# A change to a kernel

A Trainium2 kernel in raw Bass for eight cores. Each change is traced through the code before it is run; then its result is given, and at the end why.

## The inputs

From the reference program:

~~~python
kernel_name = 'mk_xattn_ffn_d1_seqx_r4_6da7fd'
~~~

The reference program's inputs, by name, type and shape, before any split over the cores:

~~~text
x: float32 [16, 256, 512]
ctx_2048: float32 [16, 256, 512]
mask_Bx1x2048_fk1: float32 [16, 1, 512]
L0_xattn_Wq: float32 [256, 256]
L0_xattn_bq: float32 [256]
L0_xattn_Wk: float32 [256, 256]
L0_xattn_bk: float32 [256]
L0_xattn_Wv: float32 [256, 256]
L0_xattn_bv: float32 [256]
L0_ffn_lut: float32 [16]
L0_ffn_gate_idx: int32 [1376, 512]
L0_ffn_up_idx: int32 [1376, 512]
L0_ffn_down_idx: int32 [512, 1376]
~~~

## The kernel

This version passes the check below. Parts that the changes do not touch are left out, as marked.

~~~python
import math
from contextlib import ExitStack
import concourse.bass as bass
from concourse import mybir
ALU = mybir.AluOpType
ACT = mybir.ActivationFunctionType
X = mybir.AxisListType.X
F32 = mybir.dt.float32
F16 = mybir.dt.float16
BF16 = mybir.dt.bfloat16
F32R = mybir.dt.float32r
I32 = mybir.dt.int32
U32 = mybir.dt.uint32
U16 = mybir.dt.uint16
F8 = mybir.dt.float8e4
P = 128
CORES = 8
BATCHES, C, T = 16, 256, 512
B = BATCHES // CORES
H, D = 16, 16
INTER, LUT = 1376, 16
KT = T // P
IT = -(-INTER // P)
ILAST = INTER - (IT - 1) * P
GATE0, UP0, DOWN0 = 0, KT * INTER, 2 * KT * INTER
WCOLS = DOWN0 + IT * T
Q = 32
LQ = LUT // 4
GROUP = 512
GROUPS = -(-WCOLS // GROUP)
LOOKS = 2 * GROUPS
REPS = 2
WIDE = 2 * GROUP
IDXS = 3
FIRST_GROUPS = 6
NEG = 1.0e6
LN2 = math.log(2.0)
EPS = 1e-5
SLOTS = 3
QPART = (0, 0, 1)
KPART = (1, 0, 0)
SEL2, SEL1, MSEL = 8, 528, 1056
SEL_AT = {"q": (SEL2, SEL1 - 4), "k": (SEL2 - 2, SEL1)}
WARM = 32
EXTRA = 3
MASKS = 4
QMASK = (0, 0, 1, 1)
KMASK = (0, 1, 0, 1)
MAXROW = 4 * 14 + EXTRA
HIGH = 0xFFFFF000
NEAREST = 1.0 + 2.0 ** -12
DW = D + 1
GT = C
NG = B * C // GT
GTT = GT // P
GATHER = 16 * 5
STEPS = 16
PAIRS = 2
TURNS = PAIRS * STEPS
QTURNS = TURNS // 4
LEAD = 11
RINGS = 2
FIRST_STEPS = ((8,), (9,), (10, 11), (12, 13), (14, 15))
NEXT_JOBS = {4: "v", 7: "q", 9: "k", 19: "v", 23: "q", 25: "k"}
MAX_TURNS = (5, 13, 21, 29)
LOOK_TURN = [1 + n * (B * TURNS - 3) // (LOOKS - 1) for n in range(LOOKS)]
def first_entries():
    steps = [("step", 0, n) for n in range(QTURNS)]
    stacks = [(name, 0, s) for s in range(2) for name in ("ks", "qs")]
    return [("mask", 0, 0), ("k", 0, 0), ("q", 0, 0)] + stacks[0:2] + steps + [("max", 0, 0)] + stacks[2:4]
def entries_of(b, m):
    last = b == B - 1
    made = []
    if b == 0 and m < len(FIRST_STEPS):
        made += [("step", b, n) for n in FIRST_STEPS[m]]
    elif m + LEAD < TURNS:
        made.append(("step", b, m + LEAD))
    elif not last:
        made.append(("step", b + 1, m + LEAD - TURNS))
    if m in MAX_TURNS and not (last and m == MAX_TURNS[-1]):
        s = MAX_TURNS.index(m) + 1
        made.append(("max", b + s // 4, s % 4))
    if m in NEXT_JOBS and not last:
        made.append((NEXT_JOBS[m], b + 1, m // (TURNS // 2)))
    return made
FIRST = first_entries()
HELD = [("k", 0, 1), ("q", 0, 1), ("v", 0, 0), ("v", 0, 1)]
RING = FIRST + [e for b in range(B) for m in range(TURNS) for e in entries_of(b, m)]
PLACE = {e: i for i, e in enumerate(RING)}
BY_ACT = [e for e in RING if e[0] in ("ks", "qs")]
BY_DVE = [e for e in RING if e[0] not in ("ks", "qs")]
def looks_at(b, m):
    return [n for n in range(LOOKS) if LOOK_TURN[n] == b * TURNS + m]
def group_width(k):
    return min(GROUP, WCOLS - k * GROUP)
def hot_turn(k, t):
    return LOOK_TURN[2 * k - 3] + 1 + t if k > 1 else t
def spread_turn(j):
    return hot_turn(2 * j - 3, 1) + 1
def words_turn(k):
    return spread_turn(k // 2) - 2 + k % 2
def wait(eng, sem, value):
    if value > 0:
        eng.wait_ge(sem, value)
def settle(eng, sem):
    eng.sem_inc(sem, 1)
def batches(body):
    for b in range(B):
        body(b, b % 2, last=b == B - 1)
def build(nc, x, ctx, mask, wq, bq, wk, bk, wv, bv, lut, idx, out):
    xmid = nc.dram_tensor("xmid", [B, C, T], F32, kind="Internal").ap()
    mask_rows = nc.dram_tensor("mask_rows", [B, 2, 2 * D, T], F32, kind="Internal").ap()
    den_rows = nc.dram_tensor("den_rows", [2, H // 2, T], F32, kind="Internal").ap()
    with ExitStack() as keep:
        w = keep.enter_context(nc.sbuf_tensor("w", [P, 2, WCOLS], F16))
        scales = keep.enter_context(nc.sbuf_tensor("scales", [P, 4], F32))
        ident16 = keep.enter_context(nc.sbuf_tensor("ident16", [P, P], F16))
# ... lines 118 to 120 left out
def layer(nc, st, x, ctx, mask, wq, bq, wk, bk, wv, bv, lut, idx, xmid, mask_rows, den_rows,
          w, scales, ident16, out):
    def sb(name, shape, dt=F32):
        return st.enter_context(nc.sbuf_tensor(name, shape, dt))
    def sb_in(some, name, shape, dt=F32):
        return some.enter_context(nc.sbuf_tensor(name, shape, dt))
    def sem(name):
        return st.enter_context(nc.semaphore(name))
# ... lines 129 to 179 left out
    xg = sb("xg", [P, 2, GTT, T])
    xs = sb("xs", [P, 2, T])
    xh = sb("xh", [P, GTT, 2, T], F16)
    xt = sb("xt", [P, 2, 2, KT, GT], F16)
# ... lines 184 to 190 left out
    ht = sb("ht", [P, IT, 2, GT], F16)
    res = sb("res", [P, 2, T])
# ... lines 193 to 195 left out
    with ExitStack() as some:
        ps_s = some.enter_context(nc.psum_tensor("ps_s", [P, 2 * RINGS, 512], F32))
        ps_j = some.enter_context(nc.psum_tensor("ps_j", [P, 512], F32))
        ps_t = some.enter_context(nc.psum_tensor("ps_t", [P, 2, 512], F32))
        ps_o = some.enter_context(nc.psum_tensor("ps_o", [P, 512], F32))
    ps_x = st.enter_context(nc.psum_tensor("ps_x", [P, 2, 1024], F16))
    ps_g = st.enter_context(nc.psum_tensor("ps_g", [P, 2, 512], F32))
    ps_u = st.enter_context(nc.psum_tensor("ps_u", [P, 2, 512], F32))
    ps_d = st.enter_context(nc.psum_tensor("ps_d", [P, 2, 512], F32))
    settled = sem("settled")
# ... lines 206 to 211 left out
    ring_out = sem("ring_out")
# ... lines 213 to 217 left out
    look_out = sem("look_out")
# ... lines 219 to 248 left out
    exp_done = sem("exp_done")
# ... lines 250 to 266 left out
    fdv = sem("f_dv")
    xh_rdy = sem("f_xh_rdy")
    turned = sem("f_turned")
    xt_rdy = sem("f_xt_rdy")
    gate_done = sem("f_gate_done")
    up_done = sem("f_up_done")
    sil_rdy = sem("f_sil_rdy")
    h_rdy = sem("f_h_rdy")
    ht_rdy = sem("f_ht_rdy")
    down_done = sem("f_down_done")
    f_res_rdy = sem("f_res_rdy")
    f_stored = [sem("f_stored0"), sem("f_stored1")]
    def width(i):
        return P if i < IT - 1 else ILAST
    def group_rows(a, n):
        return a[n, :, :].rearrange("(t p) f -> p t f", p=P)
    NSTACK = 16 * 2 * SLOTS
    def by_dma(b, s):
        return b + 1 if s >= 2 else b
    def place_of(e):
        if e in HELD:
            return (ps_t[:, 0, :], ps_t[:, 1, :], ps_j[:], ps_o[:])[HELD.index(e)]
        at = 2 * (PLACE[e] % RINGS)
        return ps_s[:, at:at + 2, :] if e[0] in ("step", "ks", "qs") else ps_s[:, at, :]
    def filled(eng, e):
        if e in HELD:
            eng.wait_ge(hold_done, HELD.index(e) + 1)
        else:
            eng.wait_ge(ring_done, PLACE[e] + 1)
    def drained(eng, e):
        if e in HELD:
            eng.wait_ge(hold_out, HELD.index(e) + 1)
        elif e in BY_ACT:
            eng.wait_ge(ring_act, BY_ACT.index(e) + 1)
        else:
            eng.wait_ge(ring_out, BY_DVE.index(e) + 1)
    def parts_of(name, b, half):
        if (name, b, half) in HELD:
            return {"k": o_sb, "q": rows2}[name]
        return {"k": (k0, kp)[b], "q": (q0, qp)[b]}[name]
    def rows_of(name, b, half):
        return {"k": o_sb, "q": rows2}[name] if (name, b, half) in FIRST else parts_of(name, b, half)
    def spread_words(eng, j):
        n = min(WIDE, WCOLS - j * WIDE)
        eng.wait_ge(words_rdy, min(2 * j + 2, GROUPS))
        wait(eng, hot_rdy, 2 * (j - 1))
        settle(eng, settled)
        for a in range(4):
            eng.dma_start(spread[a:P:4, j % REPS, :, 0:n // 2].bitcast(U16), words[:, j % 2, 0:n]
                          ).then_inc(spread_in[j % REPS], 16)
    def spread_mask(eng, b, s):
        for side, dst in ((0, qs), (1, ks)):
            rows = mask_rows[bass.ds(b, 1), side, :, :].rearrange("o s t -> (o s) t")
            eng.dma_start(dst[EXTRA:P:4, s // 2, 2 * (s % 2):2 * (s % 2) + 2, :],
                          rows.unsqueeze(1).to_broadcast([2 * D, 2, T])).then_inc(mask_set[s], 16)
    def make_words(eng, k):
        j, at = k // 2, k % 2 * GROUP
        n = group_width(k)
        eng.wait_ge(idx_in[k % IDXS], 16 * (k // IDXS + 1))
        if j >= 2 and k % 2 == 0:
            eng.wait_ge(spread_in[j % REPS], 64 * (j // REPS))
        eng.activation(words[:, j % 2, at:at + n], idx_sb[:, k % IDXS, 0:n], ACT.Exp, scale=LN2).then_inc(words_rdy, 1)
    def cut_low(eng, e, cuts):
        low = parts_of(*e)[:, 1, :]
        eng.wait_ge(hi_rdy, cuts + 1)
        eng.tensor_tensor(low.bitcast(F32R) if e in FIRST else low, rows_of(*e)[:, 1, :], rows_of(*e)[:, 0, :],
                          ALU.subtract).then_inc(parts_rdy, 1)
    with nc.Block() as block:
        @block.sync
        def _(sp):
            def load_rows(b):
                sp.dma_start(xn[:], x[bass.ds(b, 1), :, :].rearrange("o (p t) f -> p (o t) f", p=P)
                             ).then_inc(rows_in, 16)
            def load_context(b, par):
                sp.dma_start(cm[:], ctx[bass.ds(b, 1), :, :].rearrange("o (p t) f -> p (o t) f", p=P)
                             ).then_inc(ctx_in, 16)
                sp.dma_start(mb[:, par, :], mask[bass.ds(b, 1), 0, :].to_broadcast([P, T])).then_inc(mb_in, 16)
            def stack(b, s, readers):
                half, g2 = s // 2, s % 2
                for which, name in enumerate("kq" if b == 0 else "qk"):
                    dst, parts = {"q": (qs, QPART), "k": (ks, KPART)}[name]
                    src = parts_of(name, b, half)
                    sp.wait_ge(parts_rdy, b * 4 + 2 * half + which + 1)
                    settle(sp, settled)
                    wait(sp, t_done, readers)
                    for slot in range(SLOTS):
                        sp.dma_start(dst[slot:P:4, half, 2 * g2:2 * g2 + 2, :],
                                     src[64 * g2:64 * g2 + 64, parts[slot], :]).then_inc(stack_in[s], 16)
            def gather(b, s):
                if 4 * b + s == 0:
                    return
                half, g2 = ((s - 1) % 4) // 2, (s - 1) % 2
                sp.wait_ge(o_rdy, b * 4 + s)
                settle(sp, settled)
                wait(sp, res_rdy, b * 2 + (-2, -1, -1, 0)[s])
                for i in range(4):
                    sp.dma_start(num[64 * g2 + 16 * i:64 * g2 + 16 * i + 16, half, :],
                                 o_sb[32 * i:32 * i + 16, g2, :]).then_inc(gathered[g2], 16)
                sp.dma_start(den[32 * g2:32 * g2 + 32, half, :], o_sb[D:P:32, g2, :]).then_inc(gathered[g2], 16)
            def max_rows(n, half, g2):
                drained(sp, ("max", n // 4, n % 4))
                for part in range(2):
                    sp.dma_start(qs[MAXROW + 4 * part:P:64, half, 2 * g2:2 * g2 + 2, :],
                                 mt[:, g2, part, :]).then_inc(max_in, 16)
            load_rows(0)
            load_context(0, 0)
            sp.wait_ge(mparts_rdy, 1)
            sp.wait_ge(blank_out, 16)
            for b in range(B):
                sp.dma_start(mask_rows[b, 1, :, :].rearrange("(h j) t -> h j t", j=D)[:, 14:16, :],
# ... lines 377 to 382 left out
            for j in range(REPS):
                spread_words(sp, j)
            max_rows(0, 0, 0)
            sp.wait_ge(hold_done, 2)
            load_rows(1)
            stack(0, 2, 0)
            sp.wait_ge(hold_done, len(HELD))
            load_context(1, 1)
            def load_group(n):
                sp.wait_ge(stored, (n + 1) * 32)
                settle(sp, settled)
                sp.dma_start(xg[:, n % 2, :, :], group_rows(xmid, n)).then_inc(x_sem[n % 2], 16)
            def body(b, par, last=False):
                for turn in range(TURNS):
                    if turn == 2 * (1 - b):
                        stack(b, 3, b * TURNS)
                    if turn in (2, 10, 18, 26):
                        gather(b, turn // QTURNS)
                    if turn in (6, 14, 22):
                        s = turn // QTURNS + 1
                        max_rows(b * 4 + s, s // 2, s % 2)
                    if turn == 12 and not last:
                        stack(b + 1, 0, b * TURNS + QTURNS)
                    if turn == 17 and not last:
                        stack(b + 1, 1, b * TURNS + 2 * QTURNS)
                    if turn == 24 and last:
                        load_group(0)
                    if turn == 28 and not last:
                        stack(b + 1, 2, b * TURNS + 3 * QTURNS)
                    if turn == 30 and not last:
                        max_rows(b * 4 + 4, 0, 0)
                    for j in range(REPS, -(-GROUPS // 2)):
                        if spread_turn(j) == b * TURNS + turn:
                            spread_words(sp, j)
            batches(body)
            gather(B, 0)
            for n in range(NG):
                if n + 1 < NG:
                    load_group(n + 1)
                for t in range(GTT):
                    sp.wait_ge(f_res_rdy, n * GTT + (t + 1))
                    settle(sp, settled)
                    sp.dma_start(out[n, t * P:(t + 1) * P, :], res[:, t, :]).then_inc(f_stored[t], 16)
            for q in f_stored:
                sp.wait_ge(q, 16 * NG)
        @block.gpsimd
        def _(pool):
            pool.memset(zero[:, 0, :], 0.0).then_inc(blank_rdy, 1)
            pool.wait_ge(ones_set, 1)
            for b in range(B):
                pool.dma_start(num[b:P:32, 0, :], mask[b, :, :].to_broadcast([4, T])).then_inc(mask_in, 16)
            pool.memset(ident[:], 0.0).then_inc(ident_rdy, 1)
            pool.wait_ge(ident_rdy, 1)
            pool.affine_select(out=ident[:], in_=ident[:], compare_op=ALU.not_equal, fill=1.0, base=0,
                               pattern=[[-1, P]], channel_multiplier=1).then_inc(ident_rdy, 1)
            pool.dma_start(mask_sq[:], mask.rearrange("b o (j p) -> (b o j) p", p=P)).then_inc(mask_sq_in, 16)
            pool.memset(sel, 0.0).then_inc(sel_rdy, 1)
            pool.wait_ge(sel_rdy, 1)
            pool.wait_ge(ident_rdy, 2)
            for base, slot in ((SEL2, 0), (SEL2, 1), (SEL1, 0)):
                pool.tensor_copy(sel[:, base:base + 4 * P].rearrange("p (x s c) -> p x s c", s=SLOTS + 1, c=2)[:, :, slot, :].bitcast(F32R),
                                 ident[:].rearrange("p (x c) -> p x c", c=2)).then_inc(sel_rdy, 1)
            slot3 = msel.rearrange("p o (h d s) -> p o h d s", h=2, s=SLOTS + 1)
            for side, rows, row in ((0, slice(0, 2), 0), (0, slice(2, 4), 32), (1, slice(0, 4, 2), 64),
                                    (1, slice(1, 4, 2), 96), (1, slice(14, 16), 2)):
                pool.tensor_copy(slot3[:, side, :, rows, SLOTS].bitcast(F32R),
                                 ident[:, row:row + 1].unsqueeze(2).to_broadcast([P, 2, 2])).then_inc(sel_rdy, 1)
            pool.memset(vt[:, :, :, :, :, D:DW], 1.0).then_inc(ones_rdy, 1)
            def inv_std(b):
                pool.wait_ge(var_rdy, b + 1)
                pool.tensor_tensor(rstd[:], ve[:], mhalf[:], ALU.pow).then_inc(rstd_rdy, 1)
            def load_indices(k):
                wait(pool, words_rdy, k - IDXS + 1)
                pool.dma_start(idx_sb[:, k % IDXS, 0:group_width(k)], idx[:, k * GROUP:k * GROUP + group_width(k)]
                               ).then_inc(idx_in[k % IDXS], 16)
            def indices_at(turn):
                for k in range(FIRST_GROUPS, GROUPS):
                    if words_turn(k) == turn and k + IDXS < GROUPS:
                        load_indices(k + IDXS)
            def mask_values(b, par, half):
                drained(pool, ("v", b, half))
                drained(pool, ("mask", 0, 0))
                pool.tensor_tensor(vt[:, par, half, :, :, 0:D], vt[:, par, half, :, :, 0:D],
                                   mcol[:, b, :].unsqueeze(2).unsqueeze(3).to_broadcast([P, 4, 8, D]), ALU.mult
                                   ).then_inc(v_rdy, 1)
# ... lines 468 to 480 left out
            def send_inverse(b, half):
# ... lines 482 to 484 left out
                pool.dma_start(den_rows[half, :, :].rearrange("h (c t) -> (h c) t", t=64),
                               rden[:, half, :]).then_inc(bounce, 16)
                wait(pool, stored, u * 16)
                if u == 0:
                    for s in (2, 3):
# ... lines 490 to 493 left out
            def spread_inverse(b, half):
                pool.wait_ge(bounce, (b * 2 + half + 1) * 16)
                settle(pool, settled)
                pool.dma_start(rb, den_rows[half, :, :].unsqueeze(1).to_broadcast([8, D, T])
                               ).then_inc(rb_in, 16)
            def store_rows(b, half):
                u = b * 2 + half
                pool.wait_ge(rb_in, (u + 1) * 32)
                for p2 in range(2):
                    pool.wait_ge(gathered[p2], (u + 1) * GATHER)
                pool.tensor_tensor(rb, num[:, half, :], rb, ALU.mult).then_inc(res_rdy, 1)
                pool.wait_ge(res_rdy, u + 1)
                pool.tensor_tensor(xr, xr, rb, ALU.add).then_inc(sum_rdy, 1)
                pool.wait_ge(sum_rdy, u + 1)
                settle(pool, settled)
                pool.dma_start(xmid[bass.ds(b, 1), half * P:(half + 1) * P, :].rearrange("o p f -> (o p) f"),
                               xr).then_inc(stored, 16)
            def f_inv_std(n):
                pool.wait_ge(f_var_rdy, n + 1)
                pool.tensor_tensor(rstd[:], ve[:], mhalf[:], ALU.pow).then_inc(f_rstd_rdy, 1)
            def load_tm(b, par):
                m8 = mask[bass.ds(b, 1), 0, :].rearrange("o (c t) -> o c t", t=64)
                pool.dma_start(tm[:, par, :], m8.to_broadcast([8, 8, 64])).then_inc(tm_in, 16)
            def body(b, par, last=False):
                for turn in range(TURNS):
                    if turn == 0:
                        load_tm(b, par)
                    if turn == 5 and not last:
                        inv_std(b + 1)
                    if turn % QTURNS == 0 and (b > 0 if turn == 0 else not last):
                        s = turn // QTURNS - 1
                        pool.wait_ge(t_done, b * TURNS + turn)
                        settle(pool, settled)
                        spread_mask(pool, b + 1 if turn > 0 else b, s % 4)
                    if b > 0 and turn in (10, 11, 13):
                        (send_inverse, spread_inverse, store_rows)[(10, 11, 13).index(turn)](b - 1, 1)
                    if not last and NEXT_JOBS.get(turn - 1) == "v":
                        mask_values(b + 1, 1 - par, turn // (TURNS // 2))
                    if not last and turn - 2 in NEXT_JOBS and NEXT_JOBS[turn - 2] in "qk":
                        which = "qk".index(NEXT_JOBS[turn - 2])
                        cut_low(pool, ("qk"[which], b + 1, turn // (TURNS // 2)), b * 4 + 4 + 2 * (turn // (TURNS // 2)) + which)
                    if turn in (26, 27, 29):
                        (send_inverse, spread_inverse, store_rows)[(26, 27, 29).index(turn)](b, 0)
                    if turn == 28 and last:
                        f_inv_std(0)
                    indices_at(b * TURNS + turn)
            batches(body)
            send_inverse(B - 1, 1)
            spread_inverse(B - 1, 1)
            store_rows(B - 1, 1)
            pool.wait_ge(stored, 16 * 2 * B)
            for n in range(1, NG):
                f_inv_std(n)
        @block.scalar
        def _(act):
            def raise_part(e):
                rows = rows_of(*e)
                drained(act, e)
                act.activation(rows[:, 0, :], rows[:, 1, :], ACT.Copy, scale=NEAREST).then_inc(raised, 1)
            def take_out(n, p2, before):
                act.wait_ge(pv_done, n * 4 + 4)
                if n == 0:
                    for s in (2, 3):
                        act.wait_ge(stack_in[s], NSTACK)
                wait(act, gathered[p2], before * GATHER)
                act.activation(o_sb[:, p2, :], ps_o[:], ACT.Copy).then_inc(o_rdy, 1)
            def load_weight(name, half):
                w_sb, of = {"q": (wq_sb, wq), "k": (wk_sb, wk)}[name]
                cols = slice(half * P, (half + 1) * P)
                act.dma_start(w_sb[:, :, cols], of[:, cols].rearrange("(p k) o -> p k o", p=P)
                              ).then_inc(weight_in[(name, half)], 16)
            def copy_high(e, cuts):
                act.wait_ge(hi_rdy, cuts + 1)
                act.activation(parts_of(*e)[:, 0, :].bitcast(F32R), rows_of(*e)[:, 0, :], ACT.Copy).then_inc(hi_out, 1)
            def take_stack(e):
                name, _, s = e
                filled(act, e)
                act.activation({"ks": ks, "qs": qs}[name][:, s // 2, 2 * (s % 2):2 * (s % 2) + 2, :].bitcast(F32R),
                               place_of(e), ACT.Copy).then_inc(ring_act, 1)
# ... lines 573 to 584 left out
            def body(b, par, last=False):
                for m in range(TURNS):
                    g, pp = m // PAIRS, m % PAIRS
                    s = g // 4
                    if m % QTURNS == 0 and not (b == 0 and s == 0):
                        take_out(b * 4 + (s - 1), (s - 1) % 2, b * 2 + (-1, 0, 0, 1)[s])
                    act.wait_ge(t_done, b * TURNS + (m + 1))
                    if pp == 0:
                        wait(act, pv_done, b * 16 + (g - 1))
                    act.activation(probs[:, g % 2, 2 * pp:2 * pp + 2, :], ps_t[:], ACT.Exp,
                                   scale=0.25).then_inc(exp_done, 1)
                    for n in looks_at(b, m):
                        act.wait_ge(look_done, n + 1)
                        k, part = n // 2, n % 2
                        act.activation(w[:, part, k * GROUP:k * GROUP + group_width(k)], ps_j[:, 0:group_width(k)],
                                       ACT.Copy).then_inc(look_out, 1)
                    if not last and m - 1 in NEXT_JOBS and NEXT_JOBS[m - 1] in "qk":
                        which = "qk".index(NEXT_JOBS[m - 1])
                        raise_part(("qk"[which], b + 1, m // (TURNS // 2)))
                    for k in range(FIRST_GROUPS, GROUPS):
                        if words_turn(k) == b * TURNS + m:
                            make_words(act, k)
# ... lines 607 to 620 left out
                take_stack(e)
            for k in range(4, FIRST_GROUPS):
                make_words(act, k)
            act.wait_ge(blank_out, 16)
            act.wait_ge(mrow_out, 16 * (2 * MASKS + B))
            batches(body)
            def take_turned(n, par):
                for t in range(GTT):
                    act.wait_ge(turned, n * GTT + (t + 1))
                    act.activation(xt[:, par, :, :, t * P:(t + 1) * P],
                                   ps_x[:, t % 2, :].rearrange("p (a k t) -> p a k t", a=2, k=KT),
                                   ACT.Copy).then_inc(xt_rdy, 1)
            take_turned(0, 0)
            take_out(4 * B - 1, 1, 2 * B - 1)
            def group(n, par, last=False):
                for i in range(IT):
                    w = width(i)
                    act.wait_ge(gate_done, n * IT + (i + 1))
                    wait(act, h_rdy, n * IT + (i - 1))
                    act.activation(sil[0:w, i % 2, :], ps_g[0:w, i % 2, 0:GT], ACT.Silu,
                                   scale=scales[0:w, 0:1]).then_inc(sil_rdy, 1)
                if not last:
                    take_turned(n + 1, 1 - par)
            for n in range(NG):
                group(n, n % 2, last=n == NG - 1)
        @block.vector
        def _(dve):
            links = [0]
            def link(ins):
                links[0] += 1
                ins.then_inc(dv, 1)
                dve.wait_ge(dv, links[0])
            dve.memset(num[:, 0, :], 1.0).then_inc(ones_set, 1)
            dve.memset(mhalf[:], -0.5).then_inc(half_rdy, 1)
            def norm_stats(b):
# ... lines 656 to 662 left out
                link(ins)
                dve.tensor_scalar(ve[:], mv[:, :, 1], EPS, None, ALU.add).then_inc(var_rdy, 1)
            def normalise(b):
                dve.wait_ge(rstd_rdy, b + 1)
                for t in range(2):
                    ins = dve.tensor_scalar(xn[:, t, :], xn[:, t, :], mv[:, t, 0:1], rstd[:, t:t + 1],
                                            ALU.subtract, ALU.mult)
                ins.then_inc(xn_rdy, 1)
            def full(e):
                filled(dve, e)
            def cut_high(e, cuts):
                dve.wait_ge(raised, cuts + 1)
                dve.tensor_scalar(rows_of(*e)[:, 0, :].bitcast(U32), rows_of(*e)[:, 0, :].bitcast(U32), HIGH, None,
                                  ALU.bitwise_and).then_inc(hi_rdy, 1)
            def take_rows(b, par, half, name):
# ... lines 678 to 686 left out
                dve.scalar_tensor_tensor(out=rows_of(*e)[:, 1, :], in0=place_of(e), scalar=bias, in1=mb[:, par, :],
                                         op0=ALU.add, op1=ALU.mult).then_inc(hold_out if e in HELD else ring_out, 1)
            def take_v(b, par, half):
                e = ("v", b, half)
                full(e)
                wait(dve, pv_done, (b - 1) * 16)
                dve.wait_ge(bv_in, 16)
                dve.tensor_tensor(vt[:, par, half, :, :, 0:D],
                                  place_of(e).rearrange("p (j h d) -> p j h d", j=4, d=D),
                                  bv_b[:, half * P:(half + 1) * P].rearrange("p (h d) -> p h d", d=D)
                                  .unsqueeze(1).to_broadcast([P, 4, 8, D]), ALU.add
                                  ).then_inc(hold_out if e in HELD else ring_out, 1)
            def take_max(b, s):
                rows = place_of(("max", b, s))[0:16, 0:P]
                full(("max", b, s))
                wait(dve, max_in, (b * 4 + s - 1) * 32)
                link(dve.tensor_scalar(mt[:, s % 2, 0, :].bitcast(U32), rows.bitcast(U32), 0x80000000, HIGH,
                                       ALU.bitwise_xor, ALU.bitwise_and))
                dve.scalar_tensor_tensor(out=mt[:, s % 2, 1, :], in0=rows, scalar=-1.0, in1=mt[:, s % 2, 0, :],
                                         op0=ALU.mult, op1=ALU.subtract).then_inc(ring_out, 1)
            def maxima(b, n):
                s, col = n // QTURNS, n % QTURNS
                full(("step", b, n))
                dve.tensor_reduce(mx[:, s % 2, col:16:8], place_of(("step", b, n)), X, ALU.max).then_inc(ring_out, 1)
            def hot(k, t):
                n = group_width(k) // 2
# ... lines 713 to 723 left out
            def masked_inverse(b, par, half):
                u = b * 2 + half
                for p2 in range(2):
                    dve.wait_ge(gathered[p2], (u + 1) * GATHER)
                dve.wait_ge(tm_in, (b + 1) * 16)
                link(dve.reciprocal(rden[:, half, :], den[:, half, :]))
                wait(dve, bounce, (u - 1) * 16)
                dve.tensor_tensor(rden[:, half, :], rden[:, half, :], tm[:, par, :], ALU.mult
                                  ).then_inc(rden_rdy, 1)
# ... lines 733 to 748 left out
            def table_parts():
                link(dve.reciprocal(lt[:, 3:4], lt[:, 2:3]))
                link(dve.tensor_scalar(lt[:, 4:5], lt[:, 3:4], 2.0 ** 8, None, ALU.mult))
                link(dve.tensor_scalar(lut_q[:, 0, :], lut_q[:, 0, :], lt[:, 4:5], None, ALU.mult))
                link(dve.tensor_copy(lut16[:], lut_q[:, 0, :]))
                link(dve.tensor_copy(lut_q[:, 1, :], lut16[:]))
                link(dve.tensor_tensor(lut_q[:, 2, :], lut_q[:, 0, :], lut16[:], ALU.subtract))
            def table_unscale():
                link(dve.tensor_scalar(scales[:, 0:1], lt[:, 2:3], 2.0 ** -19, None, ALU.mult))
                link(dve.tensor_scalar(scales[:, 1:2], lt[:, 3:4], 2.0 ** -24, None, ALU.mult))
                link(dve.tensor_scalar(lt[:, 5:6], lt[:, 2:3], lt[:, 2:3], None, ALU.mult))
                link(dve.tensor_scalar(lt[:, 6:7], lt[:, 5:6], lt[:, 2:3], None, ALU.mult))
                link(dve.tensor_scalar(scales[:, 2:3], lt[:, 6:7], 2.0 ** -3, None, ALU.mult))
# ... lines 762 to 770 left out
            def table_diagonals():
                for part in range(2):
                    for t in range(LQ):
                        ins = dve.tensor_scalar(diag[:, part, t, :], eye[:], lut_q[:, 1 + part, t:t + 1],
                                                weight[:, 0:1], ALU.mult, ALU.mult)
                ins.then_inc(diag_rdy, 1)
# ... lines 777 to 792 left out
            dve.tensor_copy(mcol[:].rearrange("p b j -> p (b j)"), place_of(("mask", 0, 0))[:, 0:B * 4]
                            ).then_inc(ring_out, 1)
            normalise(0)
            table_unscale()
# ... lines 797 to 816 left out
            take_v(0, 0, 1)
            def f_norm(n, par):
                dve.wait_ge(x_sem[par], (n // 2 + 1) * 16)
                for t in range(GTT):
                    ins = dve.bn_stats(f_stats[:, t, :], xg[:, par, t, :])
                ins.then_inc(fdv, 1)
                dve.wait_ge(fdv, n * 2 + 1)
                settle(dve, settled)
                for t in range(GTT):
                    ins = dve.bn_aggr(f_mv[:, t, :], f_stats[:, t, :])
                ins.then_inc(fdv, 1)
                dve.wait_ge(fdv, n * 2 + 2)
                dve.tensor_scalar(ve[:], f_mv[:, :, 1], EPS, 2.0 ** -22, ALU.add, ALU.mult).then_inc(f_var_rdy, 1)
            def parts(n, par):
                dve.wait_ge(f_rstd_rdy, n + 1)
                wait(dve, turned, n * GTT)
                for t in range(GTT):
                    dve.tensor_scalar(xs[:, t % 2, :], xg[:, par, t, :], f_mv[:, t, 0:1], rstd[:, t:t + 1],
                                      ALU.subtract, ALU.mult).then_inc(xs_rdy, 1)
                    dve.wait_ge(xs_rdy, n * GTT + (t + 1))
                    dve.tensor_copy(xh[:, t, 0, :], xs[:, t % 2, :]).then_inc(xh_rdy, 1)
                    dve.wait_ge(xh_rdy, (n * GTT + t) * 2 + 1)
                    dve.tensor_tensor(xh[:, t, 1, :], xs[:, t % 2, :], xh[:, t, 0, :], ALU.subtract
                                      ).then_inc(xh_rdy, 1)
            def body(b, par, last=False):
                for m in range(TURNS):
                    for name, of, n in entries_of(b, m):
                        if name == "step":
                            maxima(of, n)
                        elif name == "max":
                            take_max(of, n)
                        elif name == "v":
                            take_v(of, 1 - par, n)
                        else:
                            take_rows(of, 1 - par, n, name)
                    if not last and m - 2 in NEXT_JOBS and NEXT_JOBS[m - 2] in "qk":
                        which = "qk".index(NEXT_JOBS[m - 2])
                        cut_high(("qk"[which], b + 1, m // (TURNS // 2)), 4 * b + 4 + 2 * (m // (TURNS // 2)) + which)
                    for k in range(1, GROUPS):
                        for t in range(2):
                            if hot_turn(k, t) == b * TURNS + m:
                                hot(k, t)
                    if m == 3 and not last:
                        norm_stats(b + 1)
                    if m == 6 and not last:
                        normalise(b + 1)
                    if m == 9 and b > 0:
                        masked_inverse(b - 1, 1 - par, 1)
                    if m == 25:
                        masked_inverse(b, par, 0)
                    if m == 27 and last:
                        f_norm(0, 0)
                    if m == 29 and last:
                        parts(0, 0)
            batches(body)
            masked_inverse(B - 1, 1, 1)
            def group(n, par, last=False):
                for i in range(IT):
                    w = width(i)
                    dve.wait_ge(sil_rdy, n * IT + (i + 1))
                    dve.wait_ge(up_done, n * IT + (i + 1))
                    if i == 0:
                        wait(dve, down_done, n * GTT)
                    dve.scalar_tensor_tensor(out=hf[0:w, i % 2, :], in0=sil[0:w, i % 2, :],
                                             scalar=scales[0:w, 1:2], in1=ps_u[0:w, i % 2, 0:GT],
                                             op0=ALU.mult, op1=ALU.mult).then_inc(h_rdy, 1)
                    dve.wait_ge(h_rdy, n * IT + (i + 1))
                    dve.tensor_copy(ht[0:w, i, 0, :], hf[0:w, i % 2, :]).then_inc(ht_rdy, 1)
                    dve.wait_ge(ht_rdy, (n * IT + i) * 2 + 1)
                    dve.tensor_tensor(ht[0:w, i, 1, :], hf[0:w, i % 2, :], ht[0:w, i, 0, :], ALU.subtract
                                      ).then_inc(ht_rdy, 1)
                if not last:
                    f_norm(n + 1, 1 - par)
                    parts(n + 1, 1 - par)
                for t in range(GTT):
                    dve.wait_ge(down_done, n * GTT + (t + 1))
                    wait(dve, f_stored[t % 2], n * 16)
                    dve.scalar_tensor_tensor(out=res[:, t % 2, :], in0=ps_d[:, t % 2, :],
                                             scalar=scales[:, 2:3], in1=xg[:, par, t, :],
                                             op0=ALU.mult, op1=ALU.add).then_inc(f_res_rdy, 1)
            for n in range(NG):
                group(n, n % 2, last=n == NG - 1)
        @block.tensor
        def _(pe):
            def project(name, b, half):
                ps = place_of((name, b, half))
                cols = slice(half * P, (half + 1) * P)
                pe.wait_ge(wv_in if name == "v" else weight_in[(name, half)], 16)
                if name == "q":
                    pe.wait_ge(xn_rdy, b + 1)
                else:
                    pe.wait_ge(ctx_in, 16 * (b + 1))
                if name == "v":
                    for j in range(4):
                        for t in range(2):
                            ins = pe.matmul(ps[:, j * P:(j + 1) * P], cm[:, t, j * P:(j + 1) * P],
                                            wv_sb[:, t, cols], start=t == 0, stop=t == 1)
                else:
                    w_sb, src = (wq_sb, xn) if name == "q" else (wk_sb, cm)
                    for t in range(2):
                        ins = pe.matmul(ps, w_sb[:, t, cols], src[:, t, :], start=t == 0, stop=t == 1)
                return ins
            def look_up(n):
                k, part = n // 2, n % 2
                wide = group_width(k)
                wait(pe, look_out, n)
                if n == 0:
                    drained(pe, ("v", 0, 0))
                pe.wait_ge(hot_rdy, k + 1)
                for e in range(LQ):
                    for g in range(4):
                        ones = onehot[:, k % 2, e % 2, g, 0:wide // 2].bitcast(F8)
                        ins = pe.matmul(ps_j[Q * g:Q * g + Q, 0:wide], diag[:, part, e, :],
                                        ones[:, e // 2:2 * wide:2], start=e == 0, stop=e == LQ - 1)
                ins.then_inc(look_done, 1)
            def pair_scores(ps, left, right, half, pair, at):
                for hp in range(2):
                    rows = slice(64 * hp, 64 * hp + 64)
                    ins = pe.matmul(ps[:, hp, :], left[rows, half, pair, at:at + P].bitcast(F32R),
                                    right[rows, half, pair, :].bitcast(F32R), start=True, stop=True)
                return ins
# ... lines 938 to 951 left out
            def fill(e):
# ... lines 953 to 975 left out
                ins.then_inc(ring_done, 1)
            def values(b, par, g):
                s, j = g // 4, g % 4
                half, h0 = s // 2, 4 * (s % 2)
                pe.wait_ge(exp_done, b * TURNS + PAIRS * (g + 1))
                if j == 0:
                    wait(pe, o_rdy, b * 4 + s)
                if g % 8 == 0:
                    pe.wait_ge(v_rdy, b * 2 + half + 1)
                if b == 0 and g == 0:
                    drained(pe, ("v", 0, 1))
                    pe.wait_ge(ones_rdy, 1)
                for i in range(4):
                    ins = pe.matmul(ps_o[32 * i:32 * i + DW, :], vt[:, par, half, j, h0 + i, :],
                                    probs[:, g % 2, i, :], start=(j == 0), stop=(j == 3))
                ins.then_inc(pv_done, 1)
            pe.wait_ge(blank_rdy, 1)
            zeros = zero[:, 0, :].bitcast(BF16)
            for _ in range(WARM):
                pe.matmul(ps_j[:], zeros[:, 0:P], zeros[:, 0:T], start=True, stop=True)
            for e in FIRST:
                fill(e)
                if e[0] == "step" and e[2] in (1, 3, 5):
                    held = HELD[e[2] // 2]
                    project(*held).then_inc(hold_done, 1)
            project(*HELD[3]).then_inc(hold_done, 1)
            pe.wait_ge(hold_out, 2)
            pe.wait_ge(diag_rdy, 1)
            def body(b, par, last=False):
                for m in range(TURNS):
                    g, pp = m // PAIRS, m % PAIRS
                    s, j = g // 4, g % 4
                    half, g2 = s // 2, s % 2
                    made = entries_of(b, m)
                    early = b == 0 and m < len(FIRST_STEPS)
                    if m % QTURNS == 0:
                        if not early:
                            for e in made:
                                fill(e)
                        if g > 0:
                            values(b, par, g - 1)
                        elif b > 0:
                            values(b - 1, 1 - par, STEPS - 1)
                        pe.wait_ge(max_in, (b * 4 + (s + 1)) * 32)
                    if m % QTURNS > 0 and not early:
                        for e in made:
                            fill(e)
                    wait(pe, exp_done, b * TURNS + m)
                    pair_scores(ps_t, ks, qs, half, 2 * g2 + pp, j * P).then_inc(t_done, 1)
                    if early:
                        for e in made:
                            fill(e)
                    for n in looks_at(b, m):
                        look_up(n)
                    if pp == 0 and j > 0:
                        values(b, par, g - 1)
            batches(body)
            def turn_rows(n, par):
                for t in range(GTT):
                    pe.wait_ge(xh_rdy, (n * GTT + (t + 1)) * 2)
                    wait(pe, xt_rdy, n * GTT + (t - 1))
                    for part in range(2):
                        for k in range(KT):
                            c = (part * KT + k) * P
                            ins = pe.transpose(ps_x[:, t % 2, c:c + P], xh[:, t, part, k * P:(k + 1) * P],
                                               ident16[:])
                    ins.then_inc(turned, 1)
            pe.wait_ge(ring_out, len(BY_DVE))
            turn_rows(0, 0)
            values(B - 1, 1, STEPS - 1)
            pe.wait_ge(look_out, LOOKS)
            pe.wait_ge(exp_done, B * TURNS)
            def group(n, par, last=False):
                pe.wait_ge(xt_rdy, (n + 1) * GTT)
                for i in range(IT):
                    wide = width(i)
                    for base, ps, done, free in ((GATE0, ps_g, gate_done, sil_rdy), (UP0, ps_u, up_done, h_rdy)):
                        wait(pe, free, n * IT + (i - 1))
                        for k in range(KT):
                            c = base + k * INTER + i * P
                            for wp, part in ((0, 0), (0, 1), (1, 0)):
                                first, end = k == 0 and wp == 0 and part == 0, k == KT - 1 and wp == 1
                                ins = pe.matmul(ps[0:wide, i % 2, 0:GT], w[:, wp, c:c + wide], xt[:, par, part, k, :],
                                                start=first, stop=end)
                        ins.then_inc(done, 1)
                if n == 0:
                    pe.wait_ge(o_rdy, 4 * B)
                pe.wait_ge(ht_rdy, (n + 1) * (2 * IT))
                for t in range(GTT):
                    wait(pe, f_res_rdy, n * GTT + (t - 1))
                    for i in range(IT):
                        wide = width(i)
                        c = DOWN0 + i * T
                        for wp, part in ((0, 0), (1, 0), (0, 1)):
                            ins = pe.matmul(ps_d[:, t % 2, :], ht[0:wide, i, part, t * P:(t + 1) * P],
                                            w[0:wide, wp, c:c + T], start=(i == 0 and wp == 0 and part == 0),
                                            stop=(i == IT - 1 and part == 1))
                    ins.then_inc(down_done, 1)
                    if t == 0 and not last:
                        turn_rows(n + 1, 1 - par)
            for n in range(NG):
                group(n, n % 2, last=n == NG - 1)
def kernel(x, ctx_2048, mask_Bx1x2048_fk1, L0_xattn_Wq, L0_xattn_bq, L0_xattn_Wk, L0_xattn_bk, L0_xattn_Wv,
           L0_xattn_bv, L0_ffn_lut, L0_ffn_gate_idx, L0_ffn_up_idx, L0_ffn_down_idx):
    import numpy as np
    import concourse.bacc as bacc
    from concourse.bass_utils import run_bass_kernel_spmd
    c = np.ascontiguousarray
    a = lambda v: np.asarray(v)
    def tiles(i):
        t = a(i).T
        pad = -t.shape[0] % P
        t = np.pad(t, ((0, pad), (0, 0)))
        return t.reshape(-1, P, t.shape[1]).transpose(1, 0, 2).reshape(P, -1)
    def by_row(v):
        v = a(v)
        return v.reshape(4, 2, 2, D, -1).transpose(0, 2, 3, 1, 4).reshape(v.shape)
    idx = np.concatenate([tiles(L0_ffn_gate_idx), tiles(L0_ffn_up_idx), tiles(L0_ffn_down_idx)], axis=1)
    shared = {
        "wq": c(by_row(L0_xattn_Wq).T), "bq": c(by_row(L0_xattn_bq).reshape(2, P).T),
        "wk": c(by_row(L0_xattn_Wk).T), "bk": c(by_row(L0_xattn_bk).reshape(2, P).T),
        "wv": c(a(L0_xattn_Wv).T), "bv": c(a(L0_xattn_bv).reshape(1, C)),
        "lut": c(a(L0_ffn_lut).reshape(1, LUT)), "idx": c(idx.reshape(4, Q, WCOLS).transpose(1, 0, 2).reshape(P, WCOLS)),
    }
    split = {"x": a(x), "ctx": a(ctx_2048), "mask": a(mask_Bx1x2048_fk1)}
    maps = [{**{n: c(v[B * core:B * core + B]) for n, v in split.items()}, **shared} for core in range(CORES)]
    nc = bacc.Bacc("TRN2", target_bir_lowering=False, num_devices=CORES, dynamic_dma_scratch_size=8192)
    args = [nc.dram_tensor(n, v.shape, mybir.dt.from_np(v.dtype), kind="ExternalInput").ap()
            for n, v in maps[0].items()]
    out = nc.dram_tensor("out", [B, C, T], F32, kind="ExternalOutput").ap()
    build(nc, *args, out)
    r = run_bass_kernel_spmd(nc, maps, core_ids=list(range(CORES)))
    return np.concatenate([r.results[core]["out"] for core in range(CORES)], axis=0)
~~~

## The check

Each version is built for the chip and then run in the instruction-level simulator with its race detector on. The run must end, and the outputs must be finite and agree with the reference within bounds. A version can fail by a data race, a semaphore race, a deadlock, NaN or inf, wrong values, a read of memory that it has not written, or a refusal by the build. The simulator fills memory that was never written with NaN and refuses most reads of bytes that still belong to an earlier tile.

## Change 1, to the kernel above

~~~diff
--- before.py
+++ after.py
@@ -280,6 +280,10 @@
         return P if i < IT - 1 else ILAST
     def group_rows(a, n):
         return a[n, :, :].rearrange("(t p) f -> p t f", p=P)
+    def down_place(t, cols):
+        return ps_g[:, 1, 0:T // 2] if cols.start else ps_d[:, t % 2, cols]
+    def down_columns(n, t):
+        return [slice(0, T)] if (n, t) != (NG - 1, GTT - 1) else [slice(0, T // 2), slice(T // 2, T)]
     NSTACK = 16 * 2 * SLOTS
     def by_dma(b, s):
         return b + 1 if s >= 2 else b
@@ -405,7 +409,7 @@
                         stack(b + 1, 0, b * TURNS + QTURNS)
                     if turn == 17 and not last:
                         stack(b + 1, 1, b * TURNS + 2 * QTURNS)
-                    if turn == 24 and last:
+                    if turn == 18 and last:
                         load_group(0)
                     if turn == 28 and not last:
                         stack(b + 1, 2, b * TURNS + 3 * QTURNS)
@@ -420,11 +424,12 @@
                 if n + 1 < NG:
                     load_group(n + 1)
                 for t in range(GTT):
-                    sp.wait_ge(f_res_rdy, n * GTT + (t + 1))
-                    settle(sp, settled)
-                    sp.dma_start(out[n, t * P:(t + 1) * P, :], res[:, t, :]).then_inc(f_stored[t], 16)
-            for q in f_stored:
-                sp.wait_ge(q, 16 * NG)
+                    for c, cols in enumerate(down_columns(n, t)):
+                        sp.wait_ge(f_res_rdy, n * GTT + (t + 1) + c)
+                        settle(sp, settled)
+                        sp.dma_start(out[n, t * P:(t + 1) * P, cols], res[:, t, cols]).then_inc(f_stored[t], 16)
+            sp.wait_ge(f_stored[0], 16 * NG)
+            sp.wait_ge(f_stored[1], 16 * (NG + 1))
         @block.gpsimd
         def _(pool):
             pool.memset(zero[:, 0, :], 0.0).then_inc(blank_rdy, 1)
@@ -534,7 +539,7 @@
                         cut_low(pool, ("qk"[which], b + 1, turn // (TURNS // 2)), b * 4 + 4 + 2 * (turn // (TURNS // 2)) + which)
                     if turn in (26, 27, 29):
                         (send_inverse, spread_inverse, store_rows)[(26, 27, 29).index(turn)](b, 0)
-                    if turn == 28 and last:
+                    if turn == 24 and last:
                         f_inv_std(0)
                     indices_at(b * TURNS + turn)
             batches(body)
@@ -630,7 +635,6 @@
                     act.activation(xt[:, par, :, :, t * P:(t + 1) * P],
                                    ps_x[:, t % 2, :].rearrange("p (a k t) -> p a k t", a=2, k=KT),
                                    ACT.Copy).then_inc(xt_rdy, 1)
-            take_turned(0, 0)
             take_out(4 * B - 1, 1, 2 * B - 1)
             def group(n, par, last=False):
                 for i in range(IT):
@@ -838,6 +842,11 @@
                     dve.wait_ge(xh_rdy, (n * GTT + t) * 2 + 1)
                     dve.tensor_tensor(xh[:, t, 1, :], xs[:, t % 2, :], xh[:, t, 0, :], ALU.subtract
                                       ).then_inc(xh_rdy, 1)
+            def take_turned(n, par):
+                for t in range(GTT):
+                    dve.wait_ge(turned, n * GTT + (t + 1))
+                    dve.tensor_copy(xt[:, par, :, :, t * P:(t + 1) * P],
+                                    ps_x[:, t % 2, :].rearrange("p (a k t) -> p a k t", a=2, k=KT)).then_inc(xt_rdy, 1)
             def body(b, par, last=False):
                 for m in range(TURNS):
                     for name, of, n in entries_of(b, m):
@@ -864,10 +873,12 @@
                         masked_inverse(b - 1, 1 - par, 1)
                     if m == 25:
                         masked_inverse(b, par, 0)
+                    if m == 23 and last:
+                        f_norm(0, 0)
+                    if m == 24 and last:
+                        parts(0, 0)
                     if m == 27 and last:
-                        f_norm(0, 0)
-                    if m == 29 and last:
-                        parts(0, 0)
+                        take_turned(0, 0)
             batches(body)
             masked_inverse(B - 1, 1, 1)
             def group(n, par, last=False):
@@ -889,11 +900,12 @@
                     f_norm(n + 1, 1 - par)
                     parts(n + 1, 1 - par)
                 for t in range(GTT):
-                    dve.wait_ge(down_done, n * GTT + (t + 1))
                     wait(dve, f_stored[t % 2], n * 16)
-                    dve.scalar_tensor_tensor(out=res[:, t % 2, :], in0=ps_d[:, t % 2, :],
-                                             scalar=scales[:, 2:3], in1=xg[:, par, t, :],
-                                             op0=ALU.mult, op1=ALU.add).then_inc(f_res_rdy, 1)
+                    for c, cols in enumerate(down_columns(n, t)):
+                        dve.wait_ge(down_done, n * GTT + (t + 1) + c)
+                        dve.scalar_tensor_tensor(out=res[:, t % 2, cols], in0=down_place(t, cols),
+                                                 scalar=scales[:, 2:3], in1=xg[:, par, t, cols],
+                                                 op0=ALU.mult, op1=ALU.add).then_inc(f_res_rdy, 1)
             for n in range(NG):
                 group(n, n % 2, last=n == NG - 1)
         @block.tensor
@@ -1001,6 +1013,16 @@
             project(*HELD[3]).then_inc(hold_done, 1)
             pe.wait_ge(hold_out, 2)
             pe.wait_ge(diag_rdy, 1)
+            def turn_rows(n, par):
+                for t in range(GTT):
+                    pe.wait_ge(xh_rdy, (n * GTT + (t + 1)) * 2)
+                    wait(pe, xt_rdy, n * GTT + (t - 1))
+                    for part in range(2):
+                        for k in range(KT):
+                            c = (part * KT + k) * P
+                            ins = pe.transpose(ps_x[:, t % 2, c:c + P], xh[:, t, part, k * P:(k + 1) * P],
+                                               ident16[:])
+                    ins.then_inc(turned, 1)
             def body(b, par, last=False):
                 for m in range(TURNS):
                     g, pp = m // PAIRS, m % PAIRS
@@ -1029,22 +1051,10 @@
                         look_up(n)
                     if pp == 0 and j > 0:
                         values(b, par, g - 1)
+                    if m == 26 and last:
+                        pe.wait_ge(ring_out, len(BY_DVE))
+                        turn_rows(0, 0)
             batches(body)
-            def turn_rows(n, par):
-                for t in range(GTT):
-                    pe.wait_ge(xh_rdy, (n * GTT + (t + 1)) * 2)
-                    wait(pe, xt_rdy, n * GTT + (t - 1))
-                    for part in range(2):
-                        for k in range(KT):
-                            c = (part * KT + k) * P
-                            ins = pe.transpose(ps_x[:, t % 2, c:c + P], xh[:, t, part, k * P:(k + 1) * P],
-                                               ident16[:])
-                    ins.then_inc(turned, 1)
-            pe.wait_ge(ring_out, len(BY_DVE))
-            turn_rows(0, 0)
-            values(B - 1, 1, STEPS - 1)
-            pe.wait_ge(look_out, LOOKS)
-            pe.wait_ge(exp_done, B * TURNS)
             def group(n, par, last=False):
                 pe.wait_ge(xt_rdy, (n + 1) * GTT)
                 for i in range(IT):
@@ -1058,21 +1068,27 @@
                                 ins = pe.matmul(ps[0:wide, i % 2, 0:GT], w[:, wp, c:c + wide], xt[:, par, part, k, :],
                                                 start=first, stop=end)
                         ins.then_inc(done, 1)
+                        if n == 0 and i == 0 and base == GATE0:
+                            values(B - 1, 1, STEPS - 1)
+                            pe.wait_ge(exp_done, B * TURNS)
                 if n == 0:
                     pe.wait_ge(o_rdy, 4 * B)
-                pe.wait_ge(ht_rdy, (n + 1) * (2 * IT))
                 for t in range(GTT):
                     wait(pe, f_res_rdy, n * GTT + (t - 1))
-                    for i in range(IT):
-                        wide = width(i)
-                        c = DOWN0 + i * T
-                        for wp, part in ((0, 0), (1, 0), (0, 1)):
-                            ins = pe.matmul(ps_d[:, t % 2, :], ht[0:wide, i, part, t * P:(t + 1) * P],
-                                            w[0:wide, wp, c:c + T], start=(i == 0 and wp == 0 and part == 0),
-                                            stop=(i == IT - 1 and part == 1))
-                    ins.then_inc(down_done, 1)
+                    for cols in down_columns(n, t):
+                        for i in range(IT):
+                            wide = width(i)
+                            c = DOWN0 + i * T
+                            if t == 0:
+                                pe.wait_ge(ht_rdy, 2 * (n * IT + (i + 1)))
+                            for wp, part in ((0, 0), (1, 0), (0, 1)):
+                                ins = pe.matmul(down_place(t, cols), ht[0:wide, i, part, t * P:(t + 1) * P],
+                                                w[0:wide, wp, c + cols.start:c + cols.stop],
+                                                start=(i == 0 and wp == 0 and part == 0), stop=(i == IT - 1 and part == 1))
+                        ins.then_inc(down_done, 1)
                     if t == 0 and not last:
                         turn_rows(n + 1, 1 - par)
+            pe.wait_ge(look_out, LOOKS)
             for n in range(NG):
                 group(n, n % 2, last=n == NG - 1)
 def kernel(x, ctx_2048, mask_Bx1x2048_fk1, L0_xattn_Wq, L0_xattn_bq, L0_xattn_Wk, L0_xattn_bk, L0_xattn_Wv,
~~~

### Trace

1. Hunks in order.
- Helpers: `down_place` gives `ps_d[:, t % 2, cols]` or `ps_g[:, 1, 0:256]`; `down_columns` splits only (n,t) = (1,1).
- SP: `load_group(0)` moves from turn 24 to 18; output DMAs per column piece; final waits are f_stored[0] 32 and f_stored[1] 48.
- Pool: `f_inv_std(0)` moves from turn 28 to 24 (ve, rstd).
- ACT: loses `take_turned(0, 0)`.
- DVE: gains a `take_turned` (ps_x to xt, xt_rdy); `f_norm` at m=23, `parts` at 24, `take_turned` at 27; residual add per piece.
- PE: `turn_rows` defined earlier and run at m=26 of the last batch; `values(B-1,1,15)` and the exp_done wait go behind gate tile 0; the look_out wait goes just before the groups; the ht_rdy wait goes per tile; the last down projection is split.

2. PSUM map. The pools inside `some` take ps_s banks 0-3, ps_j 4, ps_t 5-6, ps_o 7. After release, ps_x takes 0-1, ps_g 2-3, ps_u 4-5, ps_d 6-7.

3. Does the SP load at turn 18 have its data? `sp.wait_ge(stored, 32)`: group 0 is batch 0, with two stores of 16. The second is `store_rows(0,1)` at Pool turn 13 of b=1. A store for u=2 cannot stand in for u=1, because `wait(pool, stored, u * 16)` demands 32 first. SP turn 18 first runs gather(1,2): o_rdy 6 comes from ACT take_out(5) at m=16, which needs pv_done 24 from PE's values g=7 at m=16. Nothing there needs a later SP action.

4. DVE/Pool chain. DVE m=23 `f_norm` waits x_sem[0] 16, then gives f_var_rdy 1. Pool turn 24 waits for it and gives f_rstd_rdy 1; DVE m=24 `parts` waits for that. Pool's send_inverse at 26 needs rden_rdy from DVE m=25, later on both sides. Can Pool stuck at 24 starve DVE of indices? GROUPS = 33, LOOKS = 66, LOOK_TURN[n] = 1 + 61n//65. The last spread, j=16, is at LOOK_TURN[55]+3 = 55; its words (k=32) are at turn 53, and the indices for k=32 load at words_turn(29), earlier still. Global turn 56 is Pool's 24, so every index load precedes the block. rstd was last used by batch 1's normalise in b=0, ahead of f_var_rdy on DVE, and ve by Pool's `inv_std(1)`, which that normalise waits for. The chain is acyclic.

5. PE at m=26: ring_out must be len(BY_DVE). Steps are made while m+11 < 32, so the last is at m=20; max entries stand at 5, 13, 21, with 29 excluded. The last ring entry is made at m=21 and DVE drains it at m=21. The full count is therefore reachable, and it frees banks 0-3. BY_ACT entries are FIRST ones, long drained. xh_rdy 2 and 4 come from DVE m=24; xt_rdy targets are -1 and 0, so no wait.

6. Does DVE up to m=24 need PE beyond m=26? hot(k,t) sits at LOOK_TURN[2k-3]+1+t, after look-ups of earlier turns; hot's body is partly left out, but its placement relies on earlier turns only. Does PE's look-up at m=26 need hot work behind `take_turned` at DVE m=27? Gaps LOOK_TURN[2k]-LOOK_TURN[2k-3] are 2 or 3, so hot(k,1) is at or before the look-up's turn; also hot(27) precedes `take_turned` in the body. No deadlock.

7. Banks at turn 26-27: PE writes bank 1 while DVE reads bank 0; ACT reads ps_t (5,6) and ps_j (4), values writes bank 7. Disjoint. An fp16 read of PSUM by VectorE is legal per the Trainium skill's PSUM page, and the output is SBUF.

8. xt_rdy now has two incrementers: DVE makes 1-2, ACT makes 3-4 (`take_turned(n + 1, ...)` stays on ACT). ACT's third increment needs turned 3, which PE gives after group 0's `pe.wait_ge(xt_rdy, 2)`. So DVE's two are observed before ACT's exist. In turn_rows(1), waits of 1 and 2 are already met. Group 1 waits 4, and only all four reach it. No ambiguous wait.

9. PE group 0. `pe.wait_ge(look_out, 66)` covers w and ps_j. Gate 0 writes bank 2. Then values g=15 waits exp_done 64 and writes bank 7, whose open accumulation is untouched by bank 2's start (the zero region is one bank, per the PSUM page). Up 0 writes bank 4 (ps_j, drained); up 1 writes bank 5 (ps_t half 0) after exp_done 64. Down t=0 writes bank 6 and t=1 bank 7 after o_rdy 8. ACT's take_out(7) waits pv_done 32 from values 15, and gathered[1] 240 from the three gathers (0,2), (1,0), (1,2). Gate 0 needs no sil_rdy (target -1), so ACT is never waited for before values 15. No cycle.

10. Per-tile ht_rdy: n=0, i=0 waits 2, i=5 waits 12, i=10 waits 22; n=1, i=10 waits 44. Each tile increments twice in DVE order. For t=1 there is no wait, but t=0 has already seen all of them. For n=1 ht is overwritten after `wait(dve, down_done, 2)`.

11. Split tail, (1,1). Piece 0 is ps_d[:,1,0:256], piece 1 is ps_g[:,1,0:256] in bank 3. Bank 3's last gate was i=9; ACT's read is done, since ht_rdy 44 needs sil_rdy 22. DVE reads bank 7 for piece 0 while PE writes bank 3: different banks. down_done runs 3, 4, 5 and DVE waits 3, 4, 5. f_res_rdy runs 3, 4, 5 and SP waits 3, 4, 5. PE's waits on f_res_rdy are 1 and 2 for n=1, enough for ps_d reuse. Bank 7 is reused after f_res_rdy 2.

12. f_stored[1]: 16 from n=0, then two DMAs, total 48, with no wait between 16 and 48. DVE's wait of 16 precedes both later issues, since they need its own increments. Shapes: [128,256] on the PSUM piece, `res`, `xg` and the `out` slice; w columns c..c+256 and c+256..c+512 match. One PSUM input per add.

13. SBUF reuse under xg, xs, xh and xt: these are now written at turns 18, 24, 24 and 27 instead of 24, 29, 29 and after the batches. xt formerly followed ACT's last exp and last look-up copy. If xt shared bytes with diag, onehot, ks or qs, the move would race. The allocation lines are left out, so nothing printed shows such sharing; it remains the open risk.

14. xh and xs in group 1: parts(1) waits turned 2, so PE has read xh. xg[:,0] is read by the residual of n=0 and never reloaded, NG being 2. DVE's `f_norm(1)` needs load_group(1), hence stored 64: gather(B,0) needs o_rdy 8, which step 9 supplies; Pool's store follows masked_inverse, which DVE runs before group 0. Closed.

15. Weighing: all counts, banks and cross-engine orders printed close. The riskiest new access is the DVE's early xt write from ps_x at m=27; its PSUM side closes with `pe.wait_ge(ring_out, len(BY_DVE))` and `dve.wait_ge(turned, ...)`, its SBUF side rests on unseen allocation. The forecast is a pass, with a data race over reused SBUF as the main alternative.

Verdict before the run: it passes the check (chance of passing: 77 in 100).

### Result

The version passed the check. It also gave the right result on a Trainium2 chip.

## Why change 1 passed

A near version failed with a data race:

~~~text
PsumBankConflict: PSUM bank conflict (core 0): DVE READ(ps_d) and the earlier PE WRITE(ps_d) both use PSUM bank 7, partitions 0-31, and nothing orders them: the earlier instruction is PE instruction #2265 and engine DVE is only synchronized with PE instructions through #2245.
Prior Instruction I-4570 :  PE Matmult out=[dt.float32@ps_d_set+768:[[1024, 128], [1, 256]]] in=[dt.float16@w_set+30976:[[33280, 128], [1, 256]], dt.float16@ht_set+3200:[[5632, 128], [1, 128]]] start_tensor_calc=False stop_tensor_calc=False tile_size=(128, 128) tile_position=(0, 0) 
[cut]
~~~

From that version to this one:

~~~diff
--- before.py
+++ after.py
@@ -281,4 +281,6 @@
     def group_rows(a, n):
         return a[n, :, :].rearrange("(t p) f -> p t f", p=P)
+    def down_place(t, cols):
+        return ps_g[:, 1, 0:T // 2] if cols.start else ps_d[:, t % 2, cols]
     def down_columns(n, t):
         return [slice(0, T)] if (n, t) != (NG - 1, GTT - 1) else [slice(0, T // 2), slice(T // 2, T)]
@@ -902,5 +904,5 @@
                     for c, cols in enumerate(down_columns(n, t)):
                         dve.wait_ge(down_done, n * GTT + (t + 1) + c)
-                        dve.scalar_tensor_tensor(out=res[:, t % 2, cols], in0=ps_d[:, t % 2, cols],
+                        dve.scalar_tensor_tensor(out=res[:, t % 2, cols], in0=down_place(t, cols),
                                                  scalar=scales[:, 2:3], in1=xg[:, par, t, cols],
                                                  op0=ALU.mult, op1=ALU.add).then_inc(f_res_rdy, 1)
@@ -1081,5 +1083,5 @@
                                 pe.wait_ge(ht_rdy, 2 * (n * IT + (i + 1)))
                             for wp, part in ((0, 0), (1, 0), (0, 1)):
-                                ins = pe.matmul(ps_d[:, t % 2, cols], ht[0:wide, i, part, t * P:(t + 1) * P],
+                                ins = pe.matmul(down_place(t, cols), ht[0:wide, i, part, t * P:(t + 1) * P],
                                                 w[0:wide, wp, c + cols.start:c + cols.stop],
                                                 start=(i == 0 and wp == 0 and part == 0), stop=(i == IT - 1 and part == 1))
~~~

The riskiest place is the split last down projection. `down_columns` makes two pieces for (n, t) = (1, 1), and the PE goes into piece 1 with no wait while the DVE adds piece 0. `down_place` keeps them apart: piece 0 is `ps_d[:, 1, 0:256]` in bank 7, piece 1 is `ps_g[:, 1, 0:T // 2]` in bank 3. Bank 3 was last written by gate tile i=9, whose Silu read is implied by ht_rdy 44.

The near version kept both pieces in ps_d. Its message names a PE write at `ps_d_set+768`, that is 512 + 256: t=1, columns from 256. The w offset 30976 = 16640 + 11008 + 6·512 + 256 and ht offset 3200 = 6·512 + 128 make it tile i=6, wp=1, part=0. That is the 20th matmul of piece 1, and #2245 + 20 = #2265, so #2245 is the end of piece 0, which `dve.wait_ge(down_done, n * GTT + (t + 1) + c)` with value 4 covers. The columns are disjoint, yet the bank is shared. The deciding rule is in the message and in the Trainium skill's PSUM page: two engines on one bank and quadrant must be ordered, whatever the address.

The trace in hindsight. The forecast was right. Step 11 decided it: banks 7 and 3 for the two pieces, down_done and f_res_rdy both at 3, 4, 5. One sentence of step 9 is too strong: "ACT is never waited for before values 15" overlooks `pe.wait_ge(look_out, LOOKS)`, which the PE meets before gate 0 and which counts ACT's copies. Its conclusion of no cycle stands, because ACT makes the last of those copies at LOOK_TURN[65] = 62, inside the batches and ahead of its final take_out. Recounted and correct: LOOK_TURN[55] = 52, the last spread at turn 55, gathered[1] at 240, ht_rdy 2, 12, 22 and 44, f_stored[1] at 48. Step 13 rested on left-out allocation lines, as it said; the clean run settles that doubt for the simulator, and the chip run gave the right result. Step 6 leans partly on the left-out body of `hot`; the clean run shows no deadlock there. Step 15 ranked the early xt write as riskiest, while the near version failed at the place closed in step 11.

To carry over. When an accumulation is split so that one engine reads the first piece while the PE fills the second, check that the pieces lie in different PSUM banks and not merely in different columns. Then check that the borrowed bank's last reader is implied by a wait the PE has already met.
